# A change to a kernel

A Trainium2 kernel in raw Bass. Each change is traced through the code before it is run; then its result is given, and at the end why.

## The inputs

From the reference program:

~~~python
kernel_name = 'mk_decoder_preln_d1_seqx_r4_13fee8'
~~~

The reference program's inputs, by name, type and shape:

~~~text
x: float32 [16, 128, 256]
ctx_1024: float32 [16, 128, 256]
L0_attn_Wqkv: float32 [256, 1536]
L0_attn_Wout: float32 [512, 256]
L0_xattn_w_q: float32 [1024, 256]
L0_xattn_w_k: float32 [1024, 256]
L0_xattn_w_v: float32 [1024, 256]
L0_xattn_w_o: float32 [256, 1024]
L0_ffn_W_fc: float32 [1024, 256]
L0_ffn_ln_w: float32 [1024]
L0_ffn_ln_b: float32 [1024]
L0_ffn_W_proj: float32 [256, 1024]
~~~

## The kernel

This version passes the check below. Parts that the changes do not touch are left out, as marked.

~~~python
from contextlib import ExitStack
import concourse.bass as bass
from concourse import mybir
F32 = mybir.dt.float32
F32R = mybir.dt.float32r
BF16 = mybir.dt.bfloat16
ALU = mybir.AluOpType
ACT = mybir.ActivationFunctionType
AX_X = mybir.AxisListType.X
P = 128
B, T, D = 16, 128, 256
NB = 2
G = B // NB
GT = NB * T
DC = D // P
HD = 64
H1 = 8
H2 = 16
I1 = H1 * HD
I2 = H2 * HD
F = 1024
FC = F // P
TH = 4
T1 = NB * H1 // TH
T2 = NB * H2 // TH
WP = 8
SCALE = HD ** -0.5
LN_EPS = 1e-5
GAMMA_EPS = 1e-6
class Small:
    def __init__(self, sb, tag):
        self.stats = sb(tag + "_stats", [P, NB, 6])
        self.mv = sb(tag + "_mv", [P, NB, 2])
        self.vareps = sb(tag + "_vareps", [P, NB])
        self.rstd = sb(tag + "_rstd", [P, NB])
class Norm:
    def __init__(self, small, xn, xh, xl, xh2=None, xl2=None):
        self.xn = xn
        self.xh = xh
        self.xl = xl
        self.halves = [(xh, xl), (xh2, xl2)]
        self.stats = small.stats
        self.mv = small.mv
        self.vareps = small.vareps
        self.rstd = small.rstd
class Phase:
    def __init__(self, sem, norm, tag, units, tiles=0):
        self.norm = norm
        self.U = units
        self.T = tiles
        self.stats_done = sem(tag + "_stats_done")
        self.aggr_done = sem(tag + "_aggr_done")
        self.vareps_done = sem(tag + "_vareps_done")
        self.rstd_ready = sem(tag + "_rstd_ready")
        self.xn_ready = sem(tag + "_xn_ready")
        self.lnt_done = sem(tag + "_lnt_done")
        self.xh_ready = sem(tag + "_xh_ready")
        self.xl_ready = sem(tag + "_xl_ready")
        self.pj_ready = sem(tag + "_pj_ready")
        self.out_ready = sem(tag + "_out_ready")
        self.resid_done = sem(tag + "_resid_done")
class AttentionPhase(Phase):
    def __init__(self, sem, norm, tag, units, tiles):
        super().__init__(sem, norm, tag, units, tiles)
        self.s_ready = sem(tag + "_s_ready")
        self.masked = sem(tag + "_masked")
        self.exped = sem(tag + "_exped")
        self.rc_ready = sem(tag + "_rc_ready")
        self.normed = sem(tag + "_normed")
        self.transposed = sem(tag + "_transposed")
        self.pt_ready = sem(tag + "_pt_ready")
        self.av_done = sem(tag + "_av_done")
        self.oh_ready = sem(tag + "_oh_ready")
        self.ol_ready = sem(tag + "_ol_ready")
        self.v_ready = sem(tag + "_v_ready")
        self.W = tiles // 2
    def products(self, w):
        raise NotImplementedError
    def blocks_of(self, b):
        return max(w for w in range(self.W) if any(p[0] == b for p in self.products(w))) + 1
    def pair_heads(self, buf, w):
        raise NotImplementedError
class SelfPhase(AttentionPhase):
    def __init__(self, sem, norm, tag, units, tiles):
        super().__init__(sem, norm, tag, units, tiles)
        self.roped = sem(tag + "_roped")
        self.rotated = sem(tag + "_rotated")
    def products(self, w):
        return [(b, TH * q + 2 * w + h, h, 2 * b + q, 2 * b + q) for b in range(NB) for q in range(2) for h in range(2)]
    def pair_heads(self, buf, w):
        return buf[:, :, w:4:2, :]
    def pair_bank(self, bank):
        return bank[:, :].rearrange("p (b j n) -> p b j n", b=NB, j=2)
    def scored(self, i, t):
        return i + 1
class CrossPhase(AttentionPhase):
    def __init__(self, sem, norm, tag, units, tiles):
        super().__init__(sem, norm, tag, units, tiles)
        self.ch_done = sem(tag + "_ch_done")
        self.cl_ready = sem(tag + "_cl_ready")
        self.q_ready = sem(tag + "_q_ready")
        self.ka_ready = sem(tag + "_ka_ready")
        self.kd_ready = sem(tag + "_kd_ready")
    def products(self, w):
        return [(w // 2, 2 * (4 * (w % 2) + s) + h, h, s, s) for s in range(TH) for h in range(2)]
    def pair_heads(self, buf, w):
        return buf[:, w // 2, 4 * (w % 2):4 * (w % 2) + 4, :]
    def pair_bank(self, bank):
        return bank[:, :].rearrange("p (j n) -> p j n", j=4)
    def scored(self, i, t):
        return i * self.W + t // 2 + 1
class FfnPhase(Phase):
    def __init__(self, sem, norm, tag, units):
        super().__init__(sem, norm, tag, units)
        self.g_ready = sem(tag + "_g_ready")
        self.gstats_done = sem(tag + "_gstats_done")
        self.gaggr_done = sem(tag + "_gaggr_done")
        self.gvareps_done = sem(tag + "_gvareps_done")
        self.grstd_ready = sem(tag + "_grstd_ready")
# ... lines 120 to 125 left out
def decoder_program(nc, x_d, ctxT_d, wqkv_d, wout_d, wx_d, wfcT_d, wprojT_d, lnw_d, lnb_d, const_d, out_d):
    with ExitStack() as ctx:
        nxt = [nc.sbuf_base + (-nc.sbuf_base) % 32]
        def region(nbytes):
            at = nxt[0]
            nxt[0] = at + nbytes
            return at
        def sb(name, shape, dt=F32, at=None):
# ... lines 134 to 136 left out
            if at is None:
                at = region(n + (-n) % 32)
            return nc.alloc_sbuf_tensor_at(name, shape, dt, offset=at)
        def sem(name):
            return ctx.enter_context(nc.semaphore(name))
        mx = sb("mx", [P, 4, TH])
        held = sb("held", [P, 4])
        sm = sb("sm", [P, 4, TH])
        rc = sb("rc", [P, 4, TH])
# ... lines 146 to 161 left out
        const = sb("const", [P, 3, P], at=r_const)
        cos_t, sin_t, ident = const[:, 0, :], const[:, 1, :], const[:, 2, :]
        cb = sb("cb", [P, D], at=r_const)
        ones_t = sb("ones_t", [P, P])
        mask_w = sb("mask_w", [P, TH, P], BF16)
        mask_c = sb("mask_c", [P, TH, P], BF16)
        norm_x = Norm(small_x, sb("xn", [P, NB, D]), sb("xh", [P, DC, GT], F32R), sb("xl", [P, DC, GT], F32R))
        r_m = region(8192)
        craw = sb("craw", [P, DC, GT], at=r_m)
        ch = sb("ch", [P, DC, GT], F32R, at=r_m + 2048)
        cl = sb("cl", [P, DC, GT], F32R, at=r_m + 4096)
        r_stage = region(4224)
        stage = sb("stage", [P, F], at=r_stage)
        norm_f = Norm(small_f, sb("fn", [P, NB, D], at=r_m + 6144), sb("fh", [P, DC, GT], F32R, at=r_stage + 128),
                      sb("fl", [P, DC, GT], F32R, at=r_stage + 2176))
        lnw_bc = sb("lnw_bc", [P, F])
        r_prob = region(4 * TH * P * 4)
        mask_raw = sb("mask_raw", [P, 2, P], at=r_prob)
        prob = sb("prob", [P, 4, TH * P], at=r_prob)
        probT = sb("probT", [P, 2, TH * P])
# ... lines 182 to 185 left out
        ropes = sb("ropes", [P, 2, 2, GT], at=r_g)
        g = [sb("g0", [P, F], at=r_g), sb("g1", [P, F])]
        r_q = region(H2 // 2 * GT * 4)
        q_t = sb("q_t", [P, H2 // 2, GT], at=r_q)
        gz = [sb("gz0", [P, F], at=r_q), sb("gz1", [P, F], at=r_q + 4096)]
        r_k = region(H2 // 2 * GT * 4)
        k_t = sb("k_t", [P, H2 // 2, GT], at=r_k)
        ropec = sb("ropec", [P, 4, 2, GT], at=r_k)
        r_v = region(8192)
        vA = sb("vA", [P, 2, NB, I1], at=r_v)
        vB = sb("vB", [P, NB, I2], at=r_v)
        region(64)
        r_1 = region(33024)
        w1h = sb("w1h", [P, DC, 3 * I1], F32R, at=r_1)
        w1l = sb("w1l", [P, DC, 3 * I1], F32R, at=r_1 + 12288)
        woh = sb("woh", [P, I1 // P, D], F32R, at=r_1 + 24576)
        wol = sb("wol", [P, I1 // P, D], F32R, at=r_1 + 28672)
        fraw = sb("fraw", [P, 2, DC * F], at=r_1 + 128)
        hTh = sb("hTh", [P, NB, FC, P], F32R, at=r_1 + 64)
        hTl = sb("hTl", [P, NB, FC, P], F32R, at=r_1 + 8256)
        bh = sb("bh", [P, FC, P], F32R, at=r_1 + 64)
        bl = sb("bl", [P, FC, P], F32R, at=r_1 + 4160)
        wfc = sb("wfc", [P, DC, F], F32R, at=r_1 + 16640)
        wpj = sb("wpj", [P, FC, D], F32R, at=r_1 + 24832)
        nxt[0] += (64 - nxt[0]) % 256
        r_2 = region(65536)
        w1raw = sb("w1raw", [P, DC, 3 * I1], at=r_2)
        woraw = sb("woraw", [P, I1 // P, D], at=r_2 + 12288)
        w2 = sb("w2", [P, 2, WP, F], F32R, at=r_2)
        cs_q = sb("cs_q", [P, 2, P])
        nxt[0] += (-nxt[0]) % 256
        norm_x.halves[1] = (sb("xh2", [P, DC, GT], F32R), sb("xl2", [P, DC, GT], F32R))
        assert nxt[0] <= nc.sbuf_usable_end, nxt[0]
        def ps(name):
            return ctx.enter_context(nc.psum_tensor(name, [P, 512], F32))
        ps_s = [ps("ps_s0"), ps("ps_s1")]
        ps_t = [ps("ps_t0"), ps("ps_t1")]
        ps_p = [ps("ps_p0"), ps("ps_p1")]
        ps_o = ps("ps_o")
        ps_x = ps("ps_x")
        ps_a = [ps_p[0], ps_s[0], ps_s[1], ps_x]
# ... lines 227 to 229 left out
        W1_COLS = [slice(0, 2 * P), slice(2 * P, 4 * P), slice(4 * P, 8 * P), slice(8 * P, 12 * P)]
# ... lines 231 to 234 left out
        bh_ready, bl_ready, cb_summed, cb_ready = (sem(n) for n in ("bh_ready", "bl_ready", "cb_summed", "cb_ready"))
# ... lines 236 to 238 left out
        A = SelfPhase(sem, norm_x, "a", 6, T1)
        X = CrossPhase(sem, norm_x, "b", 12, T2)
        C = FfnPhase(sem, norm_f, "c", 4)
# ... lines 242 to 246 left out
        def qk_bank(n, c):
            p, s = ps_p, ps_s
            early = {0: (s[0], s[1], ps_t[0], p[0]), 1: (p[1], ps_o, p[0], p[1]), 2: (p[1], p[0], s[0], p[1])}
            return early.get(n, (p[1], p[1], p[0], p[1]))[c] if isinstance(n, int) else (p[1], p[1], p[0], p[1])[c]
        def v_bank(n, b):
            early = {0: (ps_t[1], ps_o), 1: (ps_s[0], ps_s[1])}
            return early.get(n, ps_p)[b] if isinstance(n, int) else ps_p[b]
        late = [ps_x, ps_t[0]]
        z_bank = [ps_t[1], ps_x]
        def g_of(m, b):
            return gz[b] if isinstance(m, int) and m == G - 1 else g[b]
        def wait_if(engine, semaphore, value):
            if not isinstance(value, int) or value > 0:
                engine.wait_ge(semaphore, value)
        block = ctx.enter_context(nc.Block())
        @block.sync
        def _(sp):
            x_v = x_d.rearrange("(b t) d -> t b d", t=T)
# ... lines 265 to 274 left out
            sp.dma_start(mask_raw[:, :, :], const_d[:, 3 * P:].rearrange("p (k n) -> p k n", k=2)).then_inc(ld_m, 16)
            sp.dma_start(woraw[:, :, :], wout_d.rearrange("(c p) n -> p c n", p=P)).then_inc(ld_wo, 16)
            sp.dma_start(x_sb[:, 2 * NB:B, :], x_v[:, 2 * NB:B, :]).then_inc(ld_xr, 16)
            ctx_v = ctxT_d.rearrange("(c p) n -> p c n", p=P)
            def ctx_load(n):
                wait_if(sp, X.cl_ready, n)
                sp.dma_start(craw[:, :, :], ctx_v[:, :, bass.ds(n * GT, GT)]).then_inc(ld_ctx, 16)
            def w2_load(i):
                wait_if(sp, w2_ready, i)
                sp.dma_start(stage[:, :], wx_d[bass.ds(i, 1), :, :].rearrange("a p n -> p (a n)")).then_inc(ld_w2, 16)
            w2_load(0)
            ctx_load(0)
            sp.dma_start(lnw_bc[:, :], lnw_d.partition_broadcast(P)).then_inc(ld_ln, 16)
            sp.dma_start(lnb_col[:, :], lnb_d).then_inc(ld_ln, 16)
            with sp.Fori(1, WP) as i:
                w2_load(i)
            ctx_load(1)
            sp.wait_ge(A.out_ready, NB * G)
            sp.dma_start(fraw[:, 0, :].rearrange("p (c n) -> p c n", c=DC),
                         wfcT_d.rearrange("(c p) n -> p c n", p=P)).then_inc(ld_f, 16)
            sp.dma_start(fraw[:, 1, :].rearrange("p (c n) -> p c n", c=FC),
                         wprojT_d.rearrange("(c p) n -> p c n", p=P)).then_inc(ld_f, 16)
            with sp.Fori(2, G) as n:
                ctx_load(n)
            out_v = out_d.rearrange("(b t) d -> t b d", t=T)
            with sp.Fori(0, G - 1) as i:
                sp.wait_ge(C.resid_done, i + 1)
                sp.dma_start(out_v[:, bass.ds(NB * i, NB), :], x_sb[:, bass.ds(NB * i, NB), :]).then_inc(st_out, 16)
            for b in range(NB):
                row = NB * (G - 1) + b
                sp.wait_ge(Z.resid_done, NB + b + 1)
                sp.dma_start(out_v[:, row:row + 1, :], x_sb[:, row:row + 1, :]).then_inc(st_out, 16)
            sp.wait_ge(st_out, 16 * (G - 1 + NB))
        @block.tensor
        def _(pe):
            mm = nc.tensor.matmul
            xh, xl, fh, fl = norm_x.xh, norm_x.xl, norm_f.xh, norm_f.xl
            def product(out, lh, ll, rh, rl, first, last):
                mm(out, lh, rh, start=first, stop=False)
                mm(out, lh, rl, start=False, stop=False)
                return mm(out, ll, rh, start=False, stop=last)
            def ln_transposes(ph, n):
                pe.wait_ge(ph.xn_ready, n + 1)
                for b in range(NB):
                    for c in range(DC):
                        last = nc.tensor.transpose(ps_x[:, c * GT + b * T:c * GT + (b + 1) * T],
                                                   ph.norm.xn[:, b, c * P:(c + 1) * P], ident)
                last.then_inc(ph.lnt_done, 1)
            def av_waits(ph, i, w):
                pe.wait_ge(ph.pt_ready, 2 * (i * ph.W + w + 1))
                wait_if(pe, ph.ol_ready, i * ph.W + w)
            def tr_waits(ph, i, w):
                pe.wait_ge(ph.normed, i * ph.T + 2 * w + 2)
                wait_if(pe, ph.pt_ready, 2 * (i * ph.W + w))
            def av(ph, i, w, v, next_waits=None):
                products = ph.products(w)
                for k, (b, head, buf, h, col) in enumerate(products):
                    if next_waits is not None and k == len(products) - 2:
                        next_waits()
                    half = slice(HD * (head % 2), HD * (head % 2) + HD)
# ... lines 335 to 340 stand in the diff
                        c = j * TH + h
                        for r in range(2):
                            rows = slice(HD * r, HD * r + HD)
                            last = nc.tensor.transpose(ps_t[r][:, c * HD:(c + 1) * HD],
                                                       prob[rows, (2 * w + j) % 4, h * P:(h + 1) * P],
                                                       ident[rows, rows])
                last.then_inc(ph.transposed, 1)
            def project_out(ph, i, b, wh, wl, nj, bank):
                pe.wait_ge(ph.ol_ready, i * ph.W + ph.blocks_of(b))
                for j in range(nj):
                    last = product(bank[:, b * D:(b + 1) * D], oh[:, b, j, :], ol[:, b, j, :], wh(j), wl(j),
                                   j == 0, j == nj - 1)
                last.then_inc(ph.out_ready, 1)
            def a_qk(n, c, slot):
                xh, xl = norm_x.halves[slot]
                pe.wait_ge(A.xl_ready, n + 1)
                for ab in range(2):
                    col = (2 * c + ab) * P
                    for d in range(DC):
                        last = product(qk_bank(n, c)[:, ab * GT:(ab + 1) * GT], w1h[:, d, col:col + P],
                                       w1l[:, d, col:col + P], xh[:, d, :], xl[:, d, :], d == 0, d == DC - 1)
                last.then_inc(A.pj_ready, 1)
            def a_qk_first():
                xh, xl = norm_x.halves[0]
                bank = qk_bank(0, 0)
                pe.wait_ge(A.xh_ready, 1)
                for ab in range(2):
                    for d in range(DC):
                        out, cols = bank[:, ab * GT:(ab + 1) * GT], slice(ab * P, ab * P + P)
                        mm(out, w1h[:, d, cols], xh[:, d, :], start=ab == 0 and d == 0, stop=False)
                        mm(out, w1l[:, d, cols], xh[:, d, :], start=False, stop=False)
                pe.wait_ge(A.xl_ready, 1)
                for ab in range(2):
                    for d in range(DC):
                        out, cols = bank[:, ab * GT:(ab + 1) * GT], slice(ab * P, ab * P + P)
                        last = mm(out, w1h[:, d, cols], xl[:, d, :], start=False, stop=ab == 1 and d == DC - 1)
                last.then_inc(A.pj_ready, 1)
            def a_v(n, b, slot):
                xh, xl = norm_x.halves[slot]
                for d in range(DC):
                    last = product(v_bank(n, b)[:, :], xh[:, d, b * T:(b + 1) * T], xl[:, d, b * T:(b + 1) * T],
                                   w1h[:, d, 2 * I1:], w1l[:, d, 2 * I1:], d == 0, d == DC - 1)
                last.then_inc(A.pj_ready, 1)
            def a_s(i):
                pe.wait_ge(A.rotated, 4 * i + 4)
                wait_if(pe, A.masked, i * T1)
                pe.wait_ge(A.v_ready, NB * i + (1 if i > 1 else 2))
                for b in range(NB):
                    for q in range(2):
                        cols = slice((2 * b + q) * P, (2 * b + q + 1) * P)
                        for ab in range(2):
                            for h in range(TH):
                                r = slice(32 * h, 32 * h + 32)
                                last = mm(ps_a[h][:, cols], ropec[r, 2 * q + 1, ab, b * T:(b + 1) * T],
                                          ropec[r, 2 * q, ab, b * T:(b + 1) * T], start=ab == 0, stop=ab == 1)
                last.then_inc(A.s_ready, 1)
            def a_out(i, bank):
                for b in range(NB):
                    project_out(A, i, b, lambda j: woh[:, j, :], lambda j: wol[:, j, :], I1 // P, bank)
            def wx(k, piece, lo, hi):
                return w2[:, k, piece, lo:hi]
            def b_pairs(n, c, base, src_h, src_l, freed, per_group, count, between):
                wait_if(pe, freed, n * per_group + count)
                if between is not None:
                    pe.wait_ge(between[0], between[1] + c % 2)
                for s in range(2):
                    col = (2 * c + s) * P
                    for d in range(DC):
                        last = product(ps_p[c % 2][:, s * GT:(s + 1) * GT], wx(0, base + d, col, col + P),
                                       wx(1, base + d, col, col + P), src_h[:, d, :], src_l[:, d, :],
                                       d == 0, d == DC - 1)
                last.then_inc(X.pj_ready, 1)
            def b_q(n, c, between=None):
                pe.wait_ge(X.xl_ready, n + 1)
                freed = [(X.v_ready, 4, -1), (X.v_ready, 4, 0), (X.ka_ready, 1, 1), (X.kd_ready, 3, 1)][c]
                b_pairs(n, c, 0, xh, xl, *freed, between)
# ... lines 417 to 419 left out
            def b_v(n, b, s, between=None):
                freed, per_group, count = (X.v_ready, 4, s + 1) if b else (X.kd_ready, 3, s + 2)
                pe.wait_ge(freed, n * per_group + count)
                if between is not None:
                    pe.wait_ge(between[0], between[1] + s)
                for d in range(DC):
                    last = product(ps_p[s][:, :], ch[:, d, b * T:(b + 1) * T], cl[:, d, b * T:(b + 1) * T],
                                   wx(0, 4 + d, s * 512, s * 512 + 512), wx(1, 4 + d, s * 512, s * 512 + 512),
                                   d == 0, d == DC - 1)
                last.then_inc(X.pj_ready, 1)
            def b_s(i, w):
# ... lines 431 to 438 left out
                for s in range(TH):
                    b, pair = w // 2, 4 * (w % 2) + s
                    for h in range(2):
                        r = slice(HD * h, HD * h + HD)
                        last = mm(ps_s[h][:, s * P:(s + 1) * P], q_t[r, pair, b * T:(b + 1) * T],
                                  k_t[r, pair, b * T:(b + 1) * T], start=True, stop=True)
                last.then_inc(X.s_ready, 1)
            def b_out(i, b):
                project_out(X, i, b, lambda j: wx(0, 6 + j // 4, j % 4 * D, j % 4 * D + D),
                            lambda j: wx(1, 6 + j // 4, j % 4 * D, j % 4 * D + D), I2 // P, ps_x)
            def c_fc(m, b, freed, count, banks=ps_p):
                if isinstance(m, int) and m == G - 1:
# ... lines 451 to 453 left out
                for s in range(2):
                    pe.wait_ge(freed, count + s)
                    for d in range(DC):
                        w = wfc[:, d, s * 512:(s + 1) * 512]
                        mm(banks[s][:, :], fh[:, d, b * T:(b + 1) * T], w, start=d == 0, stop=False)
                        last = mm(banks[s][:, :], fl[:, d, b * T:(b + 1) * T], w, start=False, stop=d == DC - 1)
                    last.then_inc(C.pj_ready, 1)
            def c_tr_half(m, b, s, freed, count, banks=ps_p):
                if isinstance(m, int) and m == G - 1:
# ... lines 463 to 465 left out
                pe.wait_ge(freed, count)
                for j in range(4):
                    last = nc.tensor.transpose(banks[s][:, j * P:(j + 1) * P],
                                               g_of(m, b)[:, (4 * s + j) * P:(4 * s + j + 1) * P], ident)
                last.then_inc(C.gt_ready, 1)
            def c_tr(m, b, *freed, banks=ps_p):
                for s in range(2):
                    c_tr_half(m, b, s, *freed[s], banks=banks)
            def c_tr_waits(m, b, freed, count):
                pe.wait_ge(C.gn_ready, NB * m + b + 1)
                pe.wait_ge(freed, count)
            def c_tr_64(m, b):
                for j in range(FC):
                    for r in range(2):
                        rows = slice(HD * r, HD * r + HD)
                        last = nc.tensor.transpose(ps_p[r][:, j * HD:(j + 1) * HD], g[b][rows, j * P:(j + 1) * P],
                                                   ident[rows, rows])
# ... lines 483 to 496 left out
            ln_transposes(A, 0)
# ... lines 498 to 505 left out
            ln_transposes(A, 1)
# ... lines 507 to 511 left out
            pe.wait_ge(A.v_ready, 2)
# ... lines 513 to 522 left out
            ln_transposes(A, 2)
            tr_waits(A, 0, 0)
            tr(A, 0, 0)
# ... lines 526 to 531 left out
            tr(A, 0, 1)
# ... lines 533 to 542 left out
            tr(A, 1, 0)
# ... lines 544 to 546 left out
            ln_transposes(A, 3)
            pe.wait_ge(A.roped, 8 + 4)
            a_v(2, 1, 0)
            def a_step(i, par, m):
# ... lines 551 to 556 left out
                tr(A, i - 1, 1)
                pe.wait_ge(A.v_ready, NB * i + 2)
# ... lines 559 to 563 left out
                pe.wait_ge(A.resid_done, i - 1)
# ... lines 565 to 568 left out
                tr(A, i, 0)
# ... lines 570 to 574 left out
                if m is None:
                    ln_transposes(X, 0)
                else:
                    ln_transposes(A, m)
                pe.wait_ge(A.roped, 4 * n + 4)
                a_v(n, 1, 1 - par)
            pe.wait_ge(wo_ready, 1)
            for i in range(2, G - 2):
                a_step(i, i % 2, i + 2)
            a_step(G - 2, 0, None)
            i = G - 1
            av_waits(A, i - 1, 0)
            av(A, i - 1, 0, vA[:, 0, :, :])
            pe.wait_ge(X.xl_ready, 1)
            a_s(i)
            tr_waits(A, i - 1, 1)
            tr(A, i - 1, 1)
            pe.wait_ge(A.v_ready, NB * G)
            a_out(i - 2, ps_p[1])
            pe.wait_ge(w2_ready, 4)
            pe.wait_ge(A.masked, T1 * i + 1)
            b_q(0, 0)
            pe.wait_ge(A.resid_done, i - 1)
            b_q(0, 1)
            b_k(0, 0)
            b_k(0, 1)
            av_waits(A, i - 1, 1)
            tr_waits(A, i, 0)
            av(A, i - 1, 1, vA[:, 0, :, :])
            tr(A, i, 0)
            b_q(0, 2)
            b_q(0, 3)
            pe.wait_ge(A.masked, T1 * G)
            a_out(i - 1, ps_x)
            av_waits(A, i, 0)
            tr_waits(A, i, 1)
            av(A, i, 0, vA[:, 1, :, :])
            tr(A, i, 1)
            b_s(0, 0)
            b_k(0, 2)
            b_k(0, 3)
            av_waits(A, i, 1)
            av(A, i, 1, vA[:, 1, :, :])
            b_s(0, 1)
            pe.wait_ge(w2_ready, 6)
            b_v(0, 0, 0)
            b_v(0, 0, 1)
            pe.wait_ge(A.resid_done, G - 1)
            a_out(i, ps_x)
            def gamma_total():
                pe.wait_ge(abs_summed, 4)
                pe.wait_ge(ones_ready, 1)
                pe.wait_ge(X.masked, T2 + 6)
                mm(ps_s[0][:, 0:4], ones_t[:, :], asum[:, :], start=True, stop=True).then_inc(gam_summed, 1)
            def bias_row():
                pe.wait_ge(bl_ready, 1)
                pe.wait_ge(tern_ready, 4)
                pe.wait_ge(X.resid_done, NB + 1)
                for j in range(FC):
# ... lines 634 to 673 stand in the diff
                if not start:
                    pe.wait_ge(X.xl_ready, n + 1)
                    b_out(i - 1, 1)
                for c in range(2):
                    b_q(n, c, (C.hl_ready, 4 * mo + 1) if mo is not None else None)
# ... lines 679 to 687 stand in the diff
                for c in range(2, 4):
                    b_k(n, c)
                if mo is None:
                    b_group(i, 3)
                else:
                    b_group(i, 3, mo, X.kd_ready, 3 * n + 3)
                b_s(n, 1)
                if mo is not None:
                    pe.wait_ge(C.xl_ready, m + 1)
                    c_out(mo, 0, ps_x)
                if m is not None:
                    if isinstance(m, int) and m == 0:
                        pe.wait_ge(tern_ready, 2)
                    if mo is not None:
                        c_fc(m, 0, C.hl_ready, 4 * mo + 3)
                    else:
                        c_fc(m, 0, X.kd_ready, 3 * n + 2)
                if mo is not None:
                    c_out(mo, 1, ps_x)
                if mo is not None:
                    c_fc(m, 1, C.g_ready, 4 * m + 1)
                    pe.wait_ge(C.resid_done, mo + 1)
                elif m is not None:
                    pe.wait_ge(C.xl_ready, m + 1)
                else:
                    pe.wait_ge(X.xl_ready, n + 1)
                    pe.wait_ge(w2_ready, WP)
                b_out(i, 0)
                if mo is None and m is not None:
                    c_fc(m, 1, C.g_ready, 4 * m + 1)
                for s in range(2):
                    b_v(n, 0, s, (C.g_ready, 4 * m + 3) if m is not None else None)
            b_step(0, 1, None, None)
            b_step(1, 2, 0, None)
            bias_row()
            b_step(2, 3, 1, 0)
            with pe.Fori(3, G - 1) as i:
                b_step(i, i + 1, i - 1, i - 2)
            i, z, m, mo = G - 1, G - 1, G - 2, G - 3
            def z_ln(b):
                pe.wait_ge(Z.xn_ready, b + 1)
                if b:
                    pe.wait_ge(Z.xl_ready, b)
                for c in range(DC):
                    last = nc.tensor.transpose(ps_t[0][:, c * GT + b * T:c * GT + (b + 1) * T],
                                               norm_f.xn[:, b, c * P:(c + 1) * P], ident)
                last.then_inc(Z.lnt_done, 1)
            b_group(i, 0)
            b_s(i, 2)
            b_v(i, 1, 0)
            pe.wait_ge(X.resid_done, NB * i - 1)
            b_out(i - 1, 1)
            b_v(i, 1, 1)
# ... lines 741 to 749 stand in the diff
            b_out(i, 0)
            av_waits(X, i, 3)
            av(X, i, 3, vB)
            c_fc(m, 1, C.hl_ready, 4 * mo + 3)
            z_ln(0)
            pe.wait_ge(Z.resid_done, 1)
            b_out(i, 1)
            c_fc(z, 0, C.g_ready, 4 * m + 1, ps_s)
            c_tr(m, 0, (C.g_ready, 4 * m + 3), (C.g_ready, 4 * m + 4))
            z_ln(1)
            c_out(mo, 0, ps_t[1])
            c_fc(z, 1, C.g_ready, 4 * z + 1, ps_s)
            c_tr(m, 1, (Z.resid_done, 2), (Z.xl_ready, 2), banks=late)
            c_out(mo, 1, ps_t[1])
            c_out(m, 0, ps_o)
            c_tr(z, 0, (C.hl_ready, 4 * m + 1), (C.hl_ready, 4 * m + 2))
            c_out(m, 1, ps_o)
            c_tr(z, 1, (C.g_ready, 4 * z + 3), (C.g_ready, 4 * z + 4), banks=ps_s)
            pe.wait_ge(C.resid_done, mo + 1)
            c_out(z, 0, z_bank[0])
            c_out(z, 1, z_bank[1])
        @block.scalar
        def _(act):
            def copy(out, in_):
                return nc.scalar.activation(out, in_, ACT.Copy)
            def a_hi(n, slot):
                act.wait_ge(A.lnt_done, n + 1)
                if not (isinstance(n, int) and n < 2):
                    act.wait_ge(A.pj_ready, (n - 1) * A.U)
                copy(norm_x.halves[slot][0][:, :, :], ps_x[:, :].rearrange("p (c n) -> p c n", c=DC)).then_inc(A.xh_ready, 1)
            def x_hi(ph, n):
                act.wait_ge(ph.lnt_done, n + 1)
                wait_if(act, ph.pj_ready, n * ph.U)
                copy(ph.norm.xh[:, :, :], ps_x[:, :].rearrange("p (c n) -> p c n", c=DC)).then_inc(ph.xh_ready, 1)
            def exp(ph, i, t):
                act.wait_ge(ph.masked, i * ph.T + t + 1)
                for h in range(TH):
                    p = prob[:, t % 4, h * P:(h + 1) * P]
                    last = nc.scalar.activation(p, p, ACT.Exp, bias=mx[:, t % 4, h:h + 1], scale=-1.0,
                                                accum_out=sm[:, t % 4, h:h + 1])
                last.then_inc(ph.exped, 1)
            def pt_copy(ph, i, w):
                act.wait_ge(ph.transposed, i * ph.W + w + 1)
                wait_if(act, ph.av_done, i * ph.W + w)
                for r in range(2):
                    both = probT[:, :, :].rearrange("p j (h q) -> p (j h) q", h=TH)
                    copy(both[:, :, HD * r:HD * r + HD], ps_t[r][:, :].rearrange("p (c q) -> p c q", q=HD)
                         ).then_inc(ph.pt_ready, 1)
            def o_hi(ph, i, w):
                act.wait_ge(ph.av_done, i * ph.W + w + 1)
                wait_if(act, ph.out_ready, NB * i - (1 if ph is X and w < 2 else 0))
                copy(ph.pair_heads(oh, w), ph.pair_bank(ps_o)).then_inc(ph.oh_ready, 1)
            def a_v(n, b, par):
                act.wait_ge(A.pj_ready, n * A.U + 4 + b + 1)
                if not (isinstance(n, int) and n < 2):
                    act.wait_ge(A.av_done, (n - 1) * A.W)
                copy(vA[:, par, b, :], v_bank(n, b)[:, :]).then_inc(A.v_ready, 1)
            def table_for(func):
                nc.scalar.activation(warm[:, :], neghalf[:, 0:1], func)
# ... lines 809 to 815 left out
            def masks_out(k, m):
                copy(m[:, :, :], mask_raw[:, k, :].unsqueeze(1).to_broadcast([P, TH, P])).then_inc(masks_ready, 1)
# ... lines 818 to 847 left out
            def a_step(i, par, m):
                n = i + 1
                second = isinstance(i, int) and i == 1
# ... lines 851 to 875 left out
            with act.Fori(0, 2) as k:
# ... lines 877 to 879 left out
            def b_v(n, b, s):
                act.wait_ge(X.pj_ready, n * X.U + 8 + 2 * b + s + 1)
                if isinstance(n, int) and n == 0:
# ... lines 883 to 885 left out
                copy(vB[:, b, s * 512:(s + 1) * 512], ps_p[s][:, :]).then_inc(X.v_ready, 1)
# ... lines 887 to 926 left out
            def c_gelu(m, b, banks=ps_p):
                for s in range(2):
                    act.wait_ge(C.pj_ready, m * C.U + 2 * b + s + 1)
                    if not (isinstance(m, int) and m in (0, G - 1)):
# ... lines 931 to 933 left out
            def c_hi(m, b, banks=ps_p):
                if not (isinstance(m, int) and m == 0):
# ... lines 936 to 940 left out
            def c_hi_64(m, b):
                if not (isinstance(m, int) and m == 0):
                    act.wait_ge(C.out_ready, NB * (m - 1) + b + 1)
                act.wait_ge(C.gt_ready, 2 * (NB * m + b) + 2)
                for r in range(2):
                    copy(hTh[:, b, :, r * HD:(r + 1) * HD], ps_p[r][:, :].rearrange("p (j n) -> p j n", j=FC)
                         ).then_inc(C.hh_ready, 1)
            def z_hi(b):
                act.wait_ge(Z.lnt_done, b + 1)
                act.wait_ge(C.pj_ready, (G - 2) * C.U + 2 * (b + 1))
                copy(norm_f.xh[:, :, b * T:(b + 1) * T],
                     ps_t[0][:, :].rearrange("p (c n) -> p c n", c=DC)[:, :, b * T:(b + 1) * T]
# ... lines 953 to 1031 left out
            copy(cb[:, :], ps_x[:, 0:D]).then_inc(cb_ready, 1)
            b_step(2, 3, 1, 0)
            with act.Fori(3, G - 1) as i:
# ... lines 1035 to 1065 left out
        @block.vector
        def _(dve):
            tt = nc.vector.tensor_tensor
            def x_row(b):
                return x_sb[:, b, :] if isinstance(b, int) else x_sb[:, bass.ds(b, 1), :].rearrange("p a d -> p (a d)")
            def x_stats(ph, n):
                for b in range(NB):
                    last = nc.vector.bn_stats(ph.norm.stats[:, b, :], x_row(n * NB + b))
# ... lines 1074 to 1076 left out
                for b in range(NB):
                    last = nc.vector.bn_aggr(ph.norm.mv[:, b, :], ph.norm.stats[:, b, :])
                last.then_inc(ph.aggr_done, 1)
                dve.wait_ge(ph.aggr_done, n + 1)
                nc.vector.tensor_scalar(ph.norm.vareps[:, :], ph.norm.mv[:, :, 1], LN_EPS, None, ALU.add
                                        ).then_inc(ph.vareps_done, 1)
            def x_norm(ph, n):
                dve.wait_ge(ph.rstd_ready, n + 1)
                wait_if(dve, ph.lnt_done, n)
                for b in range(NB):
                    last = nc.vector.tensor_scalar(ph.norm.xn[:, b, :], x_row(n * NB + b), ph.norm.mv[:, b, 0:1],
                                                   ph.norm.rstd[:, b:b + 1], ALU.subtract, ALU.mult)
                last.then_inc(ph.xn_ready, 1)
            def a_lo(n, slot):
                dve.wait_ge(A.xh_ready, n + 1)
                xh, xl = norm_x.halves[slot]
                tt(xl[:, :, :], ps_x[:, :].rearrange("p (c n) -> p c n", c=DC), f32(xh[:, :, :]),
                   ALU.subtract).then_inc(A.xl_ready, 1)
            def x_lo(ph, n):
                dve.wait_ge(ph.xh_ready, n + 1)
                tt(ph.norm.xl[:, :, :], ps_x[:, :].rearrange("p (c n) -> p c n", c=DC), f32(ph.norm.xh[:, :, :]),
                   ALU.subtract).then_inc(ph.xl_ready, 1)
            def mask_max(ph, i, t):
# ... lines 1100 to 1103 left out
                for h in range(TH):
                    last = nc.vector.tensor_tensor_reduce(prob[:, t % 4, h * P:(h + 1) * P], bank[:, h * P:(h + 1) * P],
# ... lines 1106 to 1108 left out
            def recip(ph, i, t):
                dve.wait_ge(ph.exped, i * ph.T + t + 1)
# ... lines 1111 to 1115 left out
            def resid(ph, i, bank):
                dve.wait_ge(ph.out_ready, NB * i + NB)
                xs = x_sb[:, bass.ds(NB * i, NB), :]
                tt(xs, bank[:, :].rearrange("p (b d) -> p b d", b=NB), xs, ALU.add).then_inc(ph.resid_done, 1)
# ... lines 1120 to 1167 left out
            def a_step(i, par, m):
                n = i + 1
                second = isinstance(i, int) and i == 1
# ... lines 1171 to 1192 left out
                if m is None:
                    dve.wait_ge(A.lnt_done, G)
# ... lines 1195 to 1203 left out
            with dve.Fori(0, 2) as k:
# ... lines 1205 to 1228 left out
            resid(A, i - 1, ps_x)
# ... lines 1230 to 1239 left out
            resid(A, i, ps_x)
# ... lines 1241 to 1289 left out
            def h_lo_64(m, b):
                for r in range(2):
                    dve.wait_ge(C.hh_ready, 2 * (NB * m + b) + r + 1)
                    half = slice(r * HD, (r + 1) * HD)
                    tt(hTl[:, b, :, half], ps_p[r][:, :].rearrange("p (j n) -> p j n", j=FC), f32(hTh[:, b, :, half]),
                       ALU.subtract).then_inc(C.hl_ready, 1)
            def b_resid(i, b):
                dve.wait_ge(X.out_ready, NB * i + b + 1)
                row = x_row(NB * i + b)
                tt(row, ps_x[:, b * D:(b + 1) * D], row, ALU.add).then_inc(X.resid_done, 1)
# ... lines 1300 to 1302 left out
            def b_step(i, n, n2, m, mo):
# ... lines 1304 to 1322 left out
                if not start:
                    b_resid(i - 1, 1)
                    dve.wait_ge(X.resid_done, NB * (m + 1))
# ... lines 1326 to 1364 left out
                if mo is not None:
                    ffn_resid(mo, ps_x)
# ... lines 1367 to 1377 left out
            with dve.Fori(3, G - 2) as i:
# ... lines 1379 to 1381 left out
            def z_resid(b):
                dve.wait_ge(X.out_ready, NB * z + b + 1)
                row = x_row(NB * z + b)
                tt(row, ps_x[:, b * D:(b + 1) * D], row, ALU.add).then_inc(Z.resid_done, 1)
            def z_stats(b):
                dve.wait_ge(Z.resid_done, b + 1)
# ... lines 1388 to 1393 left out
            def z_norm(b):
                dve.wait_ge(Z.rstd_ready, b + 1)
                dve.wait_ge(C.lnt_done, z)
                nc.vector.tensor_scalar(norm_f.xn[:, b, :], x_row(NB * z + b), norm_f.mv[:, b, 0:1],
                                        norm_f.rstd[:, b:b + 1], ALU.subtract, ALU.mult).then_inc(Z.xn_ready, 1)
            def z_lo(b):
                dve.wait_ge(Z.xh_ready, b + 1)
                cols = slice(b * T, (b + 1) * T)
                tt(norm_f.xl[:, :, cols], ps_t[0][:, :].rearrange("p (c n) -> p c n", c=DC)[:, :, cols],
# ... lines 1403 to 1406 left out
            def z_out(b):
# ... lines 1408 to 1410 left out
                tt(row, z_bank[b][:, b * D:(b + 1) * D], row, ALU.add).then_inc(Z.resid_done, 1)
# ... lines 1412 to 1417 left out
            dve.wait_ge(X.resid_done, NB * (m + 1))
# ... lines 1419 to 1451 left out
            ffn_resid(mo, ps_t[1])
# ... lines 1453 to 1460 left out
        @block.gpsimd
        def _(pool):
            tt = nc.gpsimd.tensor_tensor
            def x_rstd(ph, n):
                pool.wait_ge(ph.vareps_done, n + 1)
                tt(ph.norm.rstd[:, :], ph.norm.vareps[:, :], neghalf[:, :], ALU.pow).then_inc(ph.rstd_ready, 1)
            def p_norm(ph, i, t):
                pool.wait_ge(ph.rc_ready, i * ph.T + t + 1)
                p = prob[:, t % 4, :].rearrange("p (h k) -> p h k", h=TH)
# ... lines 1470 to 1484 left out
            def w1_split_k(c):
                pool.wait_ge(w1h_ready, 3)
                cols = slice(2 * c * P, (2 * c + 2) * P)
# ... lines 1488 to 1511 left out
            def a_step(i, m):
# ... lines 1513 to 1515 left out
                elif not (isinstance(i, int) and i == 1):
# ... lines 1517 to 1529 left out
            with pool.Fori(2, G - 2) as i:
# ... lines 1531 to 1546 left out
            def add_bias_row(m):
                pool.wait_ge(C.xn_ready, m + 1)
                xs = x_sb[:, bass.ds(NB * m, NB), :]
                tt(xs, xs, cb[:, :].unsqueeze(1).to_broadcast([P, NB, D]), ALU.add).then_inc(C.cb_added, 1)
            def b_step(i, n, n2, m, mo):
# ... lines 1552 to 1559 left out
                if m is not None:
                    x_rstd(C, m)
                    pool.wait_ge(C.xn_ready, m + 1)
# ... lines 1563 to 1580 left out
            pool.wait_ge(cb_ready, 1)
            b_step(2, 3, 4, 1, 0)
            with pool.Fori(3, G - 2) as i:
# ... lines 1584 to 1589 left out
            def z_bias(b):
                pool.wait_ge(Z.xn_ready, b + 1)
# ... lines 1592 to 1595 left out
            pool.wait_ge(C.xn_ready, m + 1)
# ... lines 1597 to 1613 left out
def _constants():
    import numpy as np
    inv = (1.0 / np.float32(10000.0) ** (np.arange(0, HD, 2, dtype=np.float32) / np.float32(HD))).astype(np.float32)
    ang = (np.arange(T, dtype=np.float32)[None, :] * inv[:, None]).astype(np.float32)
    cos, sin = np.tile(np.cos(ang), (TH, 1)), np.tile(np.sin(ang), (TH, 1))
    q, k = np.arange(T)[:, None], np.arange(T)[None, :]
# ... lines 1620 to 1622 left out
def kernel(x, ctx_1024, L0_attn_Wqkv, L0_attn_Wout, L0_xattn_w_q, L0_xattn_w_k, L0_xattn_w_v, L0_xattn_w_o,
# ... lines 1624 to 1628 left out
    qk = wqkv[:, :2 * I1].reshape(D, 2, 2, TH, 2, 32)[:, ::-1].transpose(0, 2, 1, 4, 3, 5).reshape(D, 2 * I1)
    wqkv = np.concatenate([qk, wqkv[:, 2 * I1:]], axis=1)
    proj = [np.asarray(w).T.reshape(DC, P, I2) for w in (L0_xattn_w_q, L0_xattn_w_k, L0_xattn_w_v)]
    wo = np.asarray(L0_xattn_w_o).T.reshape(2, 4, P, D).transpose(0, 2, 1, 3).reshape(2, P, 4 * D)
    arrays = {
        "x": np.asarray(x).reshape(B * T, D),
        "ctxT": np.asarray(ctx_1024).reshape(B * T, D).T,
# ... lines 1636 to 1638 left out
        "wfcT": np.asarray(L0_ffn_W_fc).T,
        "wprojT": np.asarray(L0_ffn_W_proj).T,
        "lnw": np.asarray(L0_ffn_ln_w),
        "lnb": np.ascontiguousarray(np.asarray(L0_ffn_ln_b).reshape(FC, P).T),
# ... lines 1643 to 1647 left out
    out = nc.dram_tensor("out", (B * T, D), F32, kind="ExternalOutput").ap()
    decoder_program(nc, *aps, out)
    r = run_bass_kernel_spmd(nc, [arrays], core_ids=[0])
    return r.results[0]["out"].reshape(B, T, D)
~~~

## The check

Each version is built for the chip and then run in the instruction-level simulator with its race detector on. The run must end, and the outputs must be finite and agree with the reference within bounds. A version can fail by a data race, a semaphore race, a deadlock, NaN or inf, wrong values, a read of memory that it has not written, or a refusal by the build. The simulator fills memory that was never written with NaN and refuses most reads of bytes that still belong to an earlier tile.

## Change 1, to the kernel above

~~~diff
--- before.py
+++ after.py
@@ -335,6 +335,30 @@
                     last = mm(ps_o[half, col * P:(col + 1) * P], v[:, b, head * HD:(head + 1) * HD],
                               probT[:, buf, h * P:(h + 1) * P], start=True, stop=True)
                 last.then_inc(ph.av_done, 1)
+            def tr_with_ln(ph, i, w, ln, n):
+                def block(r, c):
+                    rows, j, h = slice(HD * r, HD * r + HD), c // TH, c % TH
+                    return nc.tensor.transpose(ps_t[r][:, c * HD:(c + 1) * HD],
+                                               prob[rows, (2 * w + j) % 4, h * P:(h + 1) * P], ident[rows, rows])
+                def ln_block(r, k):
+                    rows, b, c = slice(HD * r, HD * r + HD), k // DC, k % DC
+                    at = c * GT + b * T + HD * r
+                    return nc.tensor.transpose(ps_x[:, at:at + HD], ln.norm.xn[rows, b, c * P:(c + 1) * P],
+                                               ident[rows, rows])
+                for k in range(12):
+                    if k < 4:
+                        ln_block(0, k)
+                    else:
+                        block(0, k - 4)
+                    if k < 6:
+                        last = block(1, k)
+                    elif k < 10:
+                        last = ln_block(1, k - 6)
+                        if k == 9:
+                            last.then_inc(ln.lnt_done, 1)
+                    else:
+                        last = block(1, k - 4)
+                last.then_inc(ph.transposed, 1)
             def tr(ph, i, w):
                 for j in range(2):
                     for h in range(TH):
@@ -634,40 +658,48 @@
                     mm(ps_x[:, 0:D], bh[:, j, :], wpj[:, j, :], start=j == 0, stop=False)
                     last = mm(ps_x[:, 0:D], bl[:, j, :], wpj[:, j, :], start=False, stop=j == FC - 1)
                 last.then_inc(cb_summed, 1)
-            def b_group(i, w, mo=None, freed=None, count=None):
+            def b_group(i, w, mo=None, freed=None, count=None, ln=None, n=None, ln_freed=None):
                 pi, pw = (i, w - 1) if w else (i - 1, 3)
                 first = isinstance(i, int) and i == 0 and w == 0
                 def transposes_wait():
                     tr_waits(X, i, w)
                     if mo is not None:
                         c_tr_waits(mo, w // 2, freed, count)
+                    if ln is not None:
+                        pe.wait_ge(*ln_freed)
+                        pe.wait_ge(ln.xn_ready, n + 1)
                 if first:
                     transposes_wait()
                 else:
                     av_waits(X, pi, pw)
                     av(X, pi, pw, vB, transposes_wait)
-                tr(X, i, w)
+                if ln is not None:
+                    tr_with_ln(X, i, w, ln, n)
+                else:
+                    tr(X, i, w)
                 if mo is not None:
                     c_tr_64(mo, w // 2)
             def b_step(i, n, m, mo):
                 start = m is None
-                b_group(i, 0)
+                late_ln = start or isinstance(m, int) and m == 1
+                if late_ln:
+                    b_group(i, 0)
+                else:
+                    b_group(i, 0, ln=X, n=n, ln_freed=(X.resid_done, NB * i - 1))
                 b_s(i, 2)
                 b_v(i, 1, 0)
                 b_v(i, 1, 1)
                 if start:
-                    pe.wait_ge(A.resid_done, G)
+                    b_group(i, 1, ln=X, n=n, ln_freed=(A.resid_done, G))
+                elif late_ln:
+                    pe.wait_ge(X.resid_done, NB * i - 1)
+                    b_group(i, 1, mo, X.v_ready, 4 * i + 4, X, n, (cb_ready, 1))
                 else:
-                    pe.wait_ge(X.resid_done, NB * i - 1)
-                if isinstance(m, int) and m == 1:
-                    pe.wait_ge(cb_ready, 1)
-                ln_transposes(X, n)
-                if isinstance(m, int) and m == 0:
-                    gamma_total()
-                if mo is None:
-                    b_group(i, 1)
-                else:
-                    b_group(i, 1, mo, X.v_ready, 4 * i + 4)
+                    if mo is None:
+                        gamma_total()
+                        b_group(i, 1)
+                    else:
+                        b_group(i, 1, mo, X.v_ready, 4 * i + 4)
                 if isinstance(m, int) and m == 0:
                     pe.wait_ge(thr_step, 1)
                 b_s(i, 3)
@@ -679,9 +711,9 @@
                 for c in range(2):
                     b_k(n, c)
                 if m is not None:
-                    pe.wait_ge(X.resid_done, NB * i)
-                    ln_transposes(C, m)
-                b_group(i, 2)
+                    b_group(i, 2, ln=C, n=m, ln_freed=(X.resid_done, NB * i))
+                else:
+                    b_group(i, 2)
                 b_s(n, 0)
                 for c in range(2, 4):
                     b_q(n, c)
@@ -741,9 +773,7 @@
             b_group(i, 1)
             b_s(i, 3)
             c_tr(mo, 0, (X.v_ready, 4 * i + 3), (X.v_ready, 4 * i + 4))
-            pe.wait_ge(X.resid_done, NB * i)
-            ln_transposes(C, m)
-            b_group(i, 2)
+            b_group(i, 2, ln=C, n=m, ln_freed=(X.resid_done, NB * i))
             c_fc(m, 0, X.masked, T2 * G - 1, ps_s)
             c_tr(mo, 1, (C.hl_ready, 4 * mo + 1), (C.hl_ready, 4 * mo + 2))
             b_group(i, 3)
~~~

### Trace

1. The hunks, in order.
 - New `tr_with_ln`: sixteen 64-row transposes of `prob` into `ps_t[0]`/`ps_t[1]` and eight of `xn` into `ps_x`. It increments `lnt_done` at k=9 and `transposed` at the end.
 - `b_group` gains `ln, n, ln_freed`. The two new waits sit inside `transposes_wait`.
 - `b_step`: the X transposes move into group 0, or into group 1 for m None and m==1. `gamma_total` moves to a branch on `mo`.
 - `b_step`: the C transposes move from before group 2 to inside it.
 - Tail: the same move for C with m=G-2.

2. Are all blocks produced once?
 - r=0, ln: k=0..3. r=0, prob: k=4..11 gives c=0..7.
 - r=1, prob: k=0..5 gives c=0..5, and k=10,11 give `k - 4` = 6,7. r=1, ln: k=6..9 gives 0..3.
 - That is 16 prob blocks plus 8 ln blocks, with none missing.
 - The addresses `j * TH + h` of `tr` match `c // TH, c % TH`, and the column is `c*64` in both.

3. Is the ln layout the same?
 - k=3: b=1, c=1, at = 256+128+64r = 384 or 448. The last end is 512, inside the bank.
 - Input is 64 rows by 128 columns and output is 128 by 64. The old output at `c*GT + b*T` for 128 columns equals the two halves.
 - k=2: b=1, c=0, at = 128. k=1: b=0, c=1, at = 256. Both are correct.
 - `ident[rows, rows]` is the 64x64 diagonal block on the operand's own partitions. Types are fp32 throughout.

4. Can two row tiles write one bank at the same time? The Trainium skill's PSUM page calls that a collision.
 - Pairs by k: 0-3 are (ps_x, ps_t1), 4-5 are (ps_t0, ps_t1), 6-9 are (ps_t0, ps_x), 10-11 are (ps_t0, ps_t1).
 - No adjacent pair shares a bank. Row tile 0 leaves `ps_x` at k=3 and row tile 1 enters it at k=6.
 - Between them row tile 0 runs two blocks and row tile 1 runs block(1,4) and block(1,5), each equally long.
 - On `ps_t[1]` only r=1 writes, and on `ps_t[0]` only r=0. The preceding `av` writes `ps_o`. No overlap shows.

5. Does `lnt_done` cover all eight ln writes? The increment is on ln_block(1,3), which is issued after the r=0 ones. The Trainium skill's TensorE page states that matmuls start and end in program order even across tiles. `transposed` is on block(1,7), the final instruction. The counts stay at one per call.

6. Is `ps_x` free at each new place?
 - Step 0: `(A.resid_done, G)` is waited in group 1, as before, prior to any ps_x write.
 - Step 1: group 0 waits `X.resid_done >= 1`, the read of b_out(0,0).
 - Step 2: `X.resid_done >= 3` before group 1, then `cb_ready >= 1` inside it. Group 0 is plain, so bias_row's result is untouched.
 - Fori i=3: group 0 waits 5, and i=G-2=6 waits 11.
 - The earlier `c_out(mo, ., ps_x)` is covered by `C.resid_done, mo + 1` before `b_out(i, 0)`.
 - Later, `b_out(i-1,1)` still follows `X.xl_ready, n + 1`.

7. Does the earlier X transpose let `xh` be overwritten while in use? `x_hi` keeps `wait_if(act, ph.pj_ready, n * ph.U)`. For n=2 that is 24, reached only by b_v(1,1,1). `x_norm` waits `lnt_done`, which now fires after the reads of `xn`. The overwrite is held.

8. Is the value `X.resid_done = 2i-1` reachable before group 0 of step i? `b_out(i-1,0)` is issued at the end of step i-1. The vector engine's `b_resid(i-1,0)` must not stand behind something that group 0 supplies. Its call is in left-out lines. For i-1=1 the printed `bias_row` waits `X.resid_done, NB + 1` = 3 before PE starts step 2. So in the passing kernel that read ran without PE's step 2. The function is shared between steps, so the same is likely for the others. This closes except for differences in unseen branches.

9. Is `X.xn_ready >= n+1` reachable at group 0?
 - The tensor engine formerly needed it after b_s(i,2) and b_v(i,1,*). A deadlock would follow if `x_norm(X, n)` stood behind a mask of tile 4 in the vector queue, because b_s(i,2) now follows that wait.
 - The `n2` argument (i+2) of the vector `b_step` fits statistics running a step ahead. The calls of `x_norm` are left out, so no cycle can be shown.

10. Do the moves behind `tr_waits` make a cycle?
 - Group 1 in steps 0 and 2 now needs `normed` = 8i+4 before `lnt_done`. Tiles 2 and 3 come from b_s(i,1), issued in the previous step, or before the loop for step 0.
 - Group 2 needs 8i+6. Tiles 4 and 5 come from b_s(i,2), issued earlier in the same step.
 - A cycle would follow if `x_lo(X, n)` stood ahead of `recip(3)`, or `x_lo(C, m)` ahead of `recip(5)`. Those lines are left out.
 - `av_waits` for group 0 needs `pt_ready` after `transposed`, already given by PE. C's transposes need `X.resid_done >= 2i`, from `b_out(i-1,1)`, issued before group 2. No printed wait turns round.

11. Does `gamma_total` survive? The else branch with mo None is met only for m=0. Steps 0 and m==1 take the other arms, and Fori has mo set. It runs once, before group 1, needing `X.masked >= 14`, tiles up to 5 of i=1. These follow b_s(1,2), as before. `thr_step` is waited afterwards, unchanged.

12. In the tail, `X.resid_done >= NB*i` now sits in group 2's waits, after `b_out(i-1,1)`. C.xn is waited as m+1. `ps_x` is next written by `b_out(i,0)`, after c_fc(m,0,...). That function's left-out else branch presumably holds the `C.xl_ready` wait, and the hunk does not alter it.

13. Weighing. Data, banks and counts close on printed lines. The riskiest new access is the row-tile-1 write of `ps_x` at k=6 after row tile 0 at k=3, closed by the two `ps_t` pairs between them. The remaining risk is a deadlock through queue positions left out, above all `X.xn_ready` at group 0. The forecast is a pass.

Verdict before the run: it passes the check (chance of passing: 75 in 100).

### Result

The version failed with a data race.

~~~text
PsumBankConflict: PSUM bank conflict (core 0): PE WRITE(ps_x) and the earlier PE WRITE(ps_x) both use PSUM bank 7, partitions 0-31, and nothing orders them: the earlier instruction is PE instruction #1541 and engine PE is only synchronized with PE instructions through #1506. PSUM collision: two Tensor Engine matmuls from different row tiles (stationary operands at SBUF partitions 0 and 64, tiling mode 64x128) write the same PSUM bank quadrant (partitions 0-127 and 0-127) without ordering. The PE array runs different row tiles of one tiling mode concurrently; on trn2 this is NRT error 1004 (PSUM_COLLISION) at 4 or more fp32 columns per matmul and silently wrong sums at 1-2 columns.
Prior Instruction I-1989 :  PE Matmult out=[dt.float32@ps_x_set+384:[[512, 128], [1, 64]]] in=[dt.float32@const_74_set+256:[[384, 64], [1, 64]], dt.float32@xn_79_set+384:[[512, 64], [1, 128]]] start_tensor_calc=True stop_tensor_calc=True is_transpose=True tile_size=(64, 128) tile_position=(0, 0) 
Current Instruction I-1996 :  PE Matmult out=[dt.float32@ps_x_set+64:[[512, 128], [1, 64]]] in=[dt.float32@const_74_set+24896:[[384, 64], [1, 64]], dt.float32@xn_79_set+32768:[[512, 64], [1, 128]]] start_tensor_calc=True stop_tensor_calc=True is_transpose=True tile_size=(64, 128) tile_position=(64, 0) 
~~~

## Trying a fix

The message names two PE transposes into `ps_x`, bank 7, with no order between them. I-1989 writes from column 384 at tile position (0, 0): `ln_block(0, 3)` at k=3. I-1996 writes from column 64 at (64, 0) and reads `xn` partition 64: `ln_block(1, 0)` at k=6. Seven transposes separate their numbers, as the loop gives. PE #1541 is the earlier one, while PE has synchronized only through #1506. Step 4 took the two `ps_t` pairs between them for an order, but issue distance is no completion wait. The added `tr_with_ln` split whole-partition transposes into two row tiles. A completion wait between the halves repairs it. A semaphore per phase gives it without touching the `lnt_done` counts. X reaches this helper first with n=1, C with n=0, so the counts are n and n + 1.

~~~diff
--- before.py
+++ after.py
@@ -55,4 +55,5 @@
         self.xn_ready = sem(tag + "_xn_ready")
         self.lnt_done = sem(tag + "_lnt_done")
+        self.ln_half_done = sem(tag + "_ln_half_done")
         self.xh_ready = sem(tag + "_xh_ready")
         self.xl_ready = sem(tag + "_xl_ready")
@@ -348,5 +349,7 @@
                 for k in range(12):
                     if k < 4:
-                        ln_block(0, k)
+                        half = ln_block(0, k)
+                        if k == 3:
+                            half.then_inc(ln.ln_half_done, 1)
                     else:
                         block(0, k - 4)
@@ -354,4 +357,6 @@
                         last = block(1, k)
                     elif k < 10:
+                        if k == 6:
+                            pe.wait_ge(ln.ln_half_done, n if ln is X else n + 1)
                         last = ln_block(1, k - 6)
                         if k == 9:
~~~

The wait holds `ln_block(1, 0)` until `ln_block(0, 3)` has completed, so every row-tile-1 write of `ps_x` follows every row-tile-0 write. The increment is issued before its wait, and the next increment after it, so no new deadlock or semaphore race follows. New risks are the count across the X and C calls and a few more semaphores. The larger risk is a deadlock through left-out queue positions, from X transposes moved to group 0, which the early failure would have hidden. Chance of passing: 76 in 100.

The patched version passed the check.

The pass confirms that waiting on `ln_half_done` orders the halves and that no deadlock lay behind the race; nothing was run on a chip. It cures the fault: PE issues nothing after `block(0, 2)` until `ln_block(0, 3)` completes. "Seven transposes separate their numbers": the numbers differ by seven, six transposes lie between. "Every row-tile-1 write … follows every row-tile-0 write" holds within one call.

## Why change 1 failed

The deciding rule stands in the message and in the Trainium skill's PSUM page: different row tiles of one tiling mode may not write one bank quadrant at the same time, and software must order them. Issue distance gives no such order.

The passing kernel used full-height `ln_transposes`, so these transposes did not put two row tiles into `ps_x`.

On a chip, overlap at 64 columns would raise error 1004. Whether these two overlap is not run: six transposes lie between them, three per row tile, so harm is possible but unsettled.

The trace in hindsight. Step 4 went wrong. It found the right place and rule, then closed it on "No adjacent pair shares a bank" and on blocks "each equally long". The first is true of the pairs, but to take either as an order assumes a timing; the page asks for synchronization, and the printed loop of the failing version has no `pe.wait_ge` between k=3 and k=6. That absence showed the failure before the run.

Its count is also off. Between the named writes stand `block(1, 3)`, `block(0, 0)`, `block(1, 4)`, `block(0, 1)`, `block(1, 5)` and `block(0, 2)`: three per row tile.

Step 5's program order of start and end supports the semaphore on the last instruction, but does not keep two concurrent tiles apart in a bank. Step 13 repeated step 4's spacing as the closing line and put the greatest remaining risk in a deadlock, which the patched version did not meet. Step 12 leaned on what an unprinted branch "presumably" holds, which closes nothing.

To carry over. When two row tiles of one tiling mode write one PSUM bank quadrant, as the 64-row halves of a split transpose do here, look for a semaphore wait, direct or through another engine, or an explicit drain, that orders the last write of one row tile before the first of the other. Instructions to other banks in between are not an order.
